# A change to a kernel

A Trainium2 kernel in raw Bass. Each change is traced through the code before it is run; then its result is given, and at the end why.

## The inputs

The reference program's inputs, by name, type and shape:

~~~text
x: float32 [128, 64, 128]
ctx_1024: float32 [128, 64, 128]
mask_BxSxS2_bf1: bool [128, 64, 64]
g_xattn: float32 [4]
g_ffn: float32 [4]
L0_xattn_Wq: float32 [128, 1024]
L0_xattn_Wk: float32 [128, 1024]
L0_xattn_Wv: float32 [128, 1024]
L0_xattn_Wo: float32 [1024, 128]
L0_ffn_W_sw: float32 [128, 8]
L0_ffn_b_sw: float32 [8]
L0_ffn_W1: float32 [8, 128, 512]
L0_ffn_b1: float32 [8, 512]
L0_ffn_W2: float32 [8, 512, 128]
L0_ffn_b2: float32 [8, 128]
L1_xattn_wq: float32 [128, 128]
L1_xattn_bq: float32 [128]
L1_xattn_wk: float32 [128, 128]
L1_xattn_bk: float32 [128]
L1_xattn_wv: float32 [128, 128]
L1_xattn_bv: float32 [128]
L1_xattn_wo: float32 [128, 128]
L1_xattn_bo: float32 [128]
L1_ffn_w1: float32 [512, 128]
L1_ffn_b1: float32 [512]
L1_ffn_w2: float32 [128, 512]
L1_ffn_b2: float32 [128]
L2_xattn_Wq: float32 [128, 128]
L2_xattn_bq: float32 [128]
L2_xattn_Wk: float32 [128, 128]
L2_xattn_bk: float32 [128]
L2_xattn_Wv: float32 [128, 128]
L2_xattn_bv: float32 [128]
L2_xattn_Wo: float32 [128, 128]
L2_xattn_bo: float32 [128]
L2_ffn_router_kernel_DE: float32 [128, 8]
L2_ffn_kernel_gating_EDF: float32 [8, 128, 256]
L2_ffn_kernel_up_EDF: float32 [8, 128, 256]
L2_ffn_kernel_down_EFD: float32 [8, 256, 128]
L3_xattn_Wq: float32 [128, 128]
L3_xattn_bq: float32 [128]
L3_xattn_Wk: float32 [128, 128]
L3_xattn_bk: float32 [128]
L3_xattn_Wv: float32 [128, 128]
L3_xattn_bv: float32 [128]
L3_xattn_Wo: float32 [128, 128]
L3_xattn_bo: float32 [128]
L3_ffn_Wg: float32 [128, 8]
L3_ffn_W1: float32 [8, 128, 512]
L3_ffn_b1: float32 [8, 512]
L3_ffn_W2: float32 [8, 512, 128]
L3_ffn_b2: float32 [8, 128]
~~~

## The kernel

This version passes the check below. Parts that the changes do not touch are left out, as marked.

~~~python
from contextlib import ExitStack
import numpy as np
import concourse.bass as bass
from concourse import mybir
P = 128
ALU = mybir.AluOpType
ACT = mybir.ActivationFunctionType
F32 = mybir.dt.float32
BF16 = mybir.dt.bfloat16
U8 = mybir.dt.uint8
I32 = mybir.dt.int32
U32 = mybir.dt.uint32
AX = mybir.AxisListType
BATCH, SEQ, D = 128, 64, 128
# ... lines 15 to 19 left out
FF = 512
# ... lines 21 to 31 left out
C_IDENT, C_TRI, C_ONES, C_JMASK, C_ECOL, C_BLK, C_ITEM = 0, 128, 256, 384, 388, 396, 412
C_AMASK = C_ITEM + TOP2_TILES
C_TOKEN = C_AMASK + 8
C_COLS = C_TOKEN + TILES
# ... lines 36 to 56 left out
    def live(self, s):
        return self.i is not None or 0 <= self.t - s < self.items
    def par(self, s, buffers=2):
        return (self.t - s) % buffers
    def item(self, s):
        return self.t - s if self.i is None else self.i * self.unroll + (self.t - s)
    def done(self, s):
        if self.i is None:
            return max(0, min(self.t - s + 1, self.items))
        if s not in self.counts:
            self.counts[s] = self.eng.to_reg(self.i * self.unroll + (self.t - s + 1))
        return self.counts[s]
# ... lines 69 to 83 left out
def wait(eng, sem, count):
    if not (isinstance(count, int) and count <= 0):
        eng.wait_ge(sem, count)
class Phase:
# ... lines 88 to 98 left out
    def sb(self, name, shape, dt=F32):
        return self.ctx.enter_context(self.nc.sbuf_tensor(f"{self.name}_{name}", shape, dt))
    def ps(self, name, shape, dt=F32):
        return self.ctx.enter_context(self.nc.psum_tensor(f"{self.name}_{name}", shape, dt))
# ... lines 103 to 107 left out
def load_inputs(nc, g, t):
    with ExitStack() as ctx:
# ... lines 110 to 114 left out
        def _(sp):
            sp.dma_start(gates_raw[:, 0:4], t["g_xattn"].partition_broadcast(P)).then_inc(gates_in, 16)
            sp.dma_start(gates_raw[:, 4:8], t["g_ffn"].partition_broadcast(P)).then_inc(gates_in, 16)
            sp.dma_start(g.const[:, :], t["consts"]).then_inc(loaded, 16)
# ... lines 119 to 125 left out
        def _(dve):
# ... lines 127 to 131 left out
            nc.vector.tensor_copy(g.const_bf[:, :], g.const[:, 0:384]).then_inc(tanh_done, 1)
class Head:
# ... lines 134 to 136 left out
        self.term = ph.sb("term", [P, 2, 2, D])
# ... lines 138 to 146 left out
    def combine(self, nc, pool, t, s):
        g, par, n = self.g, t.par(s), t.done(s)
# ... lines 149 to 157 left out
        nc.gpsimd.tensor_tensor(self.term[:, 0, :, :], self.term[:, 0, :, :], self.term[:, 1, :, :], ALU.add).then_inc(self.partly, 1)
        wait(pool, self.partly, n)
        nc.gpsimd.tensor_tensor(xs, xs, self.term[:, 0, :, :], ALU.add).then_inc(self.combined, 1)
# ... lines 161 to 185 left out
        T, E, V = TILES, EXPERTS, nc.vector
# ... lines 187 to 189 left out
        done = [0]
# ... lines 191 to 256 left out
class Router:
    def __init__(self, ph, g, w, bias, kind, slots, tiles):
        self.g, self.w, self.bias, self.kind, self.slots, self.tiles = g, w, bias, kind, slots, tiles
# ... lines 260 to 271 left out
        self.chosen, self.before, self.of_batch = ph.sb("chosen", wide, BF16), ph.sb("before", [P, EXPERTS], BF16), ph.sb("of_batch", [P, EXPERTS])
# ... lines 273 to 284 left out
    def load(self, sp):
        sp.dma_start(self.w_s[:, :], self.w).then_inc(self.w_in, 16)
        if self.bias is not None:
            sp.dma_start(self.bias_s[:, :], self.bias.partition_broadcast(P)).then_inc(self.w_in, 16)
# ... lines 289 to 300 left out
    def totals(self, nc, dve):
        nc.vector.tensor_reduce(self.of_batch[:, :], self.chosen[:, :, :].rearrange("p t e -> p e t"), AX.X, ALU.add).then_inc(
# ... lines 303 to 360 left out
    def dve(self, nc, dve, t, s, updated, n_updated, read, n_read):
        g, k, V = self.g, self.tiles, nc.vector
# ... lines 363 to 395 left out
        if batch3:
# ... lines 397 to 402 left out
            for c in range(self.ks):
# ... lines 404 to 409 left out
                then(V.tensor_reduce(self.best[:, :], self.cand[:, :, :], AX.X, ALU.max), *link())
# ... lines 411 to 440 left out
def beats(t, first, n):
    return max(0, min(t - first + 1, n))
def attention_split(nc, g, name, gate_col, wq, bq, wk, bk, wv, bv, wo, bo, kind, mask=None, head=None, stream=None, router=None, weights=None, out=None):
    ITEMS = TILES // 2
    SCALE = float(1.0 / np.sqrt(np.float32(8)))
    HIDE = float(2.0 ** 100)
    folded, stable = kind == "masked", kind == "stable"
    STAT, NORM, TURN, PROJ = 1, 2, 3, 4
    SCORE, PROB, OUT, STREAM = (5, 6, 7, 8) if stable else (5, 7, 8, 9)
    SLOTS_QK, SLOTS_CTX = 4, 8
    LAST = STREAM + 1
    with ExitStack() as ctx:
        ph = Phase(nc, ctx, name)
        head = head and Head(ph, g, head)
        tail = router and Router(ph, g, *router, 2)
        weigh = weights and Weigh(ph, g, weights)
        wq_s, wk_s, wv_s = ph.sb("wq", [P, D]), ph.sb("wk", [P, D]), ph.sb("wv", [P, D])
        wo_s = ph.sb("wo", [P, 2, D]) if folded else ph.sb("wo", [P, D])
        bq_s, bk_s, bq_scaled = ph.sb("bq", [P, 1]), ph.sb("bk", [P, 1]), ph.sb("bq_scaled", [P, 1])
        bk_masked = ph.sb("bk_masked", [P, 4])
        bv_s, bv_three, bo_s = ph.sb("bv", [P, 1]), ph.sb("bv_three", [P, 3]), ph.sb("bo", [1, D])
        bias, bias_rest = ph.sb("bias", [3, 2, D]), ph.sb("bias_rest", [3, 2, D])
        bias_part, bias_rows = ph.sb("bias_part", [3, 3, 2, D], BF16), ph.sb("bias_rows", [3, 2, D], BF16)
# ... lines 464 to 467 left out
        xn, xn_t = ph.sb("xn", [P, 2, 2, D]), ph.sb("xn_t", [P, 2, 256])
        q_t, k_t = ph.sb("q_t", [P, SLOTS_QK, 256]), ph.sb("k_t", [P, SLOTS_QK, 256])
        q_m = ph.sb("q_m", [P, SLOTS_QK, 4, 256])
        k_m = None if stable else ph.sb("k_m", [P, SLOTS_QK, 4, 256])
        val = ph.sb("val", [P, 2, 2, 16, 2, 9])
        prob_t = ph.sb("prob_t", [P, 2, 4, 512])
        soft = ph.sb("soft", [P, 2, 4, 512]) if stable else None
        if not stable:
            top, rest = ph.sb("top", [P, 4, 8]), ph.sb("top_rest", [P, 4, 8])
            split, top_d = ph.sb("split", [P, 4, 4, 8], BF16), ph.sb("top_d", [P, 2, 8, P], BF16)
        recip, ctx_out = ph.sb("recip", [P, 2, 16]), ph.sb("ctx_out", [P, 2, 2, D])
        ctx_out_t = None if folded else ph.sb("ctx_out_t", [P, 2, 2, 2, 64])
        if mask is not None:
            mask_raw = ph.sb("mask_raw", [P, 2, TILES, 64], U8)
            hide = ph.sb("hide", [P, 2, TILES, 64], BF16)
        X, Z = ph.ps("X", [P, 4, 512]), ph.ps("Z", [P, 4, 512])
# ... lines 484 to 492 stand in the diff
            "weights_in cleared widened bias_filled bias_copied bias_chained ready hidden stats_part stats_done eps_done rstd_done xn_done xv_filled xv_drained qk_filled q_ready qk_drained "
            "scored s_filled top_done hi_done rest_done mid_done split_done top_filled diag_done p_filled relu_done plus_done log_done prob_done joined "
            "o_filled recip_done o_drained turned_filled turned_drained wo_filled wo_drained ranks_filled ranks_drained")
        ctx_in = [ph.sem(f"ctx_in{k}") for k in range(SLOTS_CTX)]
        q_masked = [ph.sem(f"q_masked{k}") for k in range(SLOTS_QK)]
        x_in = [ph.sem(f"x_in{k}") for k in range(8)] if stream is not None else None
        x_stored = ph.sem("x_stored")
        block = ctx.enter_context(nc.Block(no_gpsimd_drain=True))
        ident = g.const[:, C_IDENT:C_IDENT + P]
        ones_bf = g.const_bf[0:3, C_ONES:C_ONES + P]
        LOADED = 16 * (8 + 3 * folded)
        T0 = STREAM
        DEPTH = LAST + 5 if tail else LAST
        XV_BEATS, TURNED_FROM = ITEMS + PROB - TURN, T0 + 2 if folded else OUT
        TURNED_BEATS = (ITEMS + (T0 + 2 if tail else OUT)) - TURNED_FROM
        RANKS_BEATS = ITEMS + 1
        def turns(t):
            return (not folded and t.live(OUT)) or (tail and t.live(T0 + 2))
        def ranks(t):
            return tail and (t.live(T0 + 3) or tail.batch(t, T0 + 4))
# ... lines 513 to 515 left out
        def _(sp):
            def tokens(a, s, t):
                return a[t.item(s) * 2 * P:t.item(s) * 2 * P + 2 * P].rearrange("(t p) d -> p t d", p=P)
            def step(t):
# ... lines 520 to 523 left out
                if t.live(2):
                    wait(sp, xv_filled, beats(t.t - 10 + PROB, TURN, XV_BEATS) if t.t >= 10 else 0)
                    slot = t.par(2, SLOTS_CTX)
                    sp.dma_start(ctx_t[:, slot, :], g.ctx_t[:, t.item(2) * 256:t.item(2) * 256 + 256]).then_inc(ctx_in[slot], 16)
                if t.live(PROJ):
                    slot, before = t.par(PROJ, SLOTS_QK), PROJ + SLOTS_QK
                    sp.wait_ge(cleared, 1)
                    wait(sp, qk_drained if stable else q_ready, t.done(PROJ))
# ... lines 532 to 534 left out
                if t.live(STREAM + 1) and out is not None:
                    wait(sp, wo_drained, t.done(STREAM + 1))
                    sp.dma_start(tokens(out, STREAM + 1, t), g.x[:, t.item(STREAM + 1) * 2:t.item(STREAM + 1) * 2 + 2, :]).then_inc(x_stored, 16)
# ... lines 538 to 544 left out
            if folded:
                sp.dma_start(bias[:, 0, :], bv.partition_broadcast(3)).then_inc(weights_in, 16)
                sp.dma_start(bias[:, 1, :], bo.partition_broadcast(3)).then_inc(weights_in, 16)
                for h in range(2):
                    sp.dma_start(wo_s[64 * h:64 * h + 64, :, :], wo).then_inc(weights_in, 16)
                for h in range(2):
                    sp.dma_start(mask_raw[:, h, :, :], mask[h]).then_inc(weights_in, 16)
            else:
                sp.dma_start(bv_s[:, :], bv.unsqueeze(1)).then_inc(weights_in, 16)
                sp.dma_start(bo_s[:, :], bo.unsqueeze(0)).then_inc(weights_in, 16)
                sp.dma_start(wo_s[:, :], wo).then_inc(weights_in, 16)
            if tail:
                tail.load(sp)
            for t in range(2, ITEMS + STREAM + 1):
# ... lines 559 to 564 left out
        def _(pool):
            def step(t):
                if folded:
                    wait(pool, scored, t.done(SCORE))
                    tail.scatter(nc, pool, t, T0)
                if t.live(NORM):
                    wait(pool, stats_done, t.done(NORM))
                    nc.gpsimd.tensor_tensor(var_eps[:, t.par(NORM), :], mv[:, t.par(NORM), :, 1], g.eps[:, 0:2], ALU.add).then_inc(eps_done, 1)
                if tail:
                    tail.add_eps(nc, pool, t, T0 + 1)
                if t.live(NORM):
                    wait(pool, eps_done, t.done(NORM))
                    nc.gpsimd.tensor_tensor(rstd[:, t.par(NORM), :], var_eps[:, t.par(NORM), :], g.neg_half[:, 0:2],
                                            ALU.pow).then_inc(rstd_done, 1)
                if tail:
                    tail.root(nc, pool, t, T0 + 1)
                if head and t.live(1):
                    head.combine(nc, pool, t, 1)
                if stable:
                    wait(pool, o_filled, t.done(OUT))
                    tail.scatter(nc, pool, t, T0)
            def clear():
                nc.gpsimd.memset(q_m[:, :, :, :], 0.0).then_inc(cleared, 1)
                if folded:
                    pool.wait_ge(weights_in, LOADED)
                    nc.gpsimd.tensor_scalar(hide[:, 1, :, :], mask_raw[:, 1, :, :], HIDE, -HIDE, ALU.mult, ALU.add).then_inc(hidden, 1)
            for t in range(ITEMS + (T0 + tail.depth() if tail else NORM + 1) - 1):
# ... lines 592 to 599 left out
        def _(dve):
            V = nc.vector
            def prepare():
# ... lines 603 to 605 left out
                if not stable:
                    V.memset(split[:, :, :, :], 0.0)
                    V.memset(minus_ones[:, :], -1.0)
                dve.wait_ge(weights_in, LOADED)
                V.tensor_scalar(bq_scaled[:, :], bq_s[:, :], SCALE, None, ALU.mult)
                V.tensor_tensor(bk_masked[:, :], g.const[:, C_JMASK:C_JMASK + 4], bk_s[:, :].broadcast_to([P, 4]), ALU.mult)
                if not folded:
                    V.tensor_copy(bv_three[:, :], bv_s[:, :].broadcast_to([P, 3])).then_inc(widened, 1)
                    dve.wait_ge(bias_filled, 1)
                    V.memset(bias[:, 0, :], 0.0)
                    V.tensor_copy(bias[:, 1, :], X[0:3, 1, 0:D]).then_inc(bias_copied, 1)
                    dve.wait_ge(bias_copied, 1)
                V.tensor_copy(bias_part[:, 0, :, :], bias[:, :, :]).then_inc(bias_chained, 1)
                dve.wait_ge(bias_chained, 1)
                V.tensor_tensor(bias_rest[:, :, :], bias[:, :, :], bias_part[:, 0, :, :], ALU.subtract).then_inc(bias_chained, 1)
                dve.wait_ge(bias_chained, 2)
                V.tensor_copy(bias_part[:, 1, :, :], bias_rest[:, :, :]).then_inc(bias_chained, 1)
                dve.wait_ge(bias_chained, 3)
                V.tensor_tensor(bias_part[:, 2, :, :], bias_rest[:, :, :], bias_part[:, 1, :, :], ALU.subtract).then_inc(bias_chained, 1)
                dve.wait_ge(bias_chained, 4)
                V.tensor_scalar(bias[:, :, :], bias_part[:, 0, :, :], g.const[0:3, C_IDENT:C_IDENT + 1], None, ALU.mult).then_inc(bias_chained, 1)
                dve.wait_ge(bias_chained, 5)
                V.scalar_tensor_tensor(bias_rest[:, :, :], bias_part[:, 1, :, :], g.const[0:3, C_IDENT + 1:C_IDENT + 2], bias[:, :, :],
                                       ALU.mult, ALU.add).then_inc(bias_chained, 1)
                dve.wait_ge(bias_chained, 6)
                V.scalar_tensor_tensor(bias_rows[:, :, :], bias_part[:, 2, :, :], g.const[0:3, C_IDENT + 2:C_IDENT + 3], bias_rest[:, :, :],
                                       ALU.mult, ALU.add).then_inc(ready, 1)
                if folded:
# ... lines 634 to 636 left out
            def update(t):
                if t.live(STREAM):
                    wait(dve, wo_filled, t.done(STREAM))
                    xs = g.x[:, t.item(STREAM) * 2:t.item(STREAM) * 2 + 2, :]
                    V.scalar_tensor_tensor(xs, WO, g.gate[:, gate_col:gate_col + 1], xs,
                                           ALU.mult, ALU.add).then_inc(wo_drained, 1)
            def statistics(t):
                if t.live(STAT):
                    if head:
                        wait(dve, head.combined, t.done(STAT))
                    if x_in:
                        wait(dve, x_in[t.par(STAT, 8)], reused(t, STAT, 8))
                    for tile in range(2):
                        last = V.bn_stats(st[:, t.par(STAT), tile, :], g.x[:, t.item(STAT) * 2 + tile, :])
                    last.then_inc(stats_part, 1)
                    wait(dve, stats_part, t.done(STAT))
                    for tile in range(2):
                        last = V.bn_aggr(mv[:, t.par(STAT), tile, :], st[:, t.par(STAT), tile, :])
# ... lines 655 to 661 stand in the diff
                                           mv[:, t.par(NORM), tile, 0:1], rstd[:, t.par(NORM), tile:tile + 1], ALU.subtract, ALU.mult)
                last.then_inc(xn_done, 1)
            def step(t):
                n = t.done(SCORE)
                if t.live(SCORE) and not stable:
                    wait(dve, s_filled, n)
                    V.tensor_reduce(top[:, :, :].rearrange("p r a -> p (r a)"), X[:, :, :].rearrange("p r (a k) -> p (r a) k", k=64),
                                    AX.X, ALU.max).then_inc(top_done, 1)
# ... lines 670 to 674 left out
                    V.tensor_copy(split[:, :, 1, :], rest[:, :, :]).then_inc(mid_done, 1)
                    wait(dve, mid_done, n)
                    V.tensor_tensor(split[:, :, 2, :], rest[:, :, :], split[:, :, 1, :], ALU.subtract).then_inc(split_done, 1)
                if t.live(PROB) and stable:
                    for r in range(4):
                        wait(dve, relu_done, 4 * t.done(PROB) - 3 + r)
# ... lines 681 to 688 stand in the diff
                    V.tensor_tensor(ctx_out[:, t.par(OUT), :, :].rearrange("p b (h c) -> p b h c", c=8), o[:, :, :, 0:8],
                                    recip[:, :, :].unsqueeze(3).broadcast_to([P, 2, 16, 8]), ALU.mult).then_inc(o_drained, 1)
                if ranks(t):
                    if stable or not t.live(SCORE):
                        wait(dve, ranks_filled, beats(t.t, T0 + 3, RANKS_BEATS))
                    else:
                        wait(dve, top_filled, n)
                    if tail.batch(t, T0 + 4):
                        last = tail.read_counts(nc, RANKS[:, 64:128])
                    if t.live(T0 + 3):
                        last = tail.read_scores(nc, t, T0, RANKS[:, 0:16])
                    last.then_inc(ranks_drained, 1)
                if t.live(SCORE) and not stable:
                    if not ranks(t):
# ... lines 703 to 718 stand in the diff
                    prepare()
                    dve.wait_ge(ready, 1)
                step(Step(dve, ITEMS, t))
            if weigh:
                weigh.vector(nc, dve, tail)
        @block.scalar
        def _(act):
            if stable:
                nc.scalar.preload_act_table_set("natural_log_exp_and_others")
            def step(t):
                n = t.done(PROB)
                if t.live(PROB):
                    for r in range(4):
                        if r == 0:
                            wait(act, p_filled, n)
                        if stable:
                            nc.scalar.activation(soft[:, t.par(PROB), r, :], Z[:, r, :], ACT.Relu, scale=-1.0).then_inc(relu_done, 1)
                        else:
                            nc.scalar.activation(prob_t[:, t.par(PROB), r, :], Z[:, r, :], ACT.Exp).then_inc(prob_done, 1)
                if t.live(PROJ):
                    wait(act, qk_filled, t.done(PROJ))
                    nc.scalar.activation(k_t[:, t.par(PROJ, SLOTS_QK), :], QK[:, 256:512], ACT.Identity, bias=bk_s[:, :])
                    last = nc.scalar.activation(q_t[:, t.par(PROJ, SLOTS_QK), :], QK[:, 0:256], ACT.Identity, bias=bq_scaled[:, :], scale=SCALE)
                    if not stable:
                        last.then_inc(q_ready, 1)
                        for j in range(4):
                            last = nc.scalar.activation(k_m[:, t.par(PROJ, SLOTS_QK), j, :], QK[:, 256:512], ACT.Identity,
                                                        bias=bk_masked[:, j:j + 1], scale=g.const[:, C_JMASK + j:C_JMASK + j + 1])
                    last.then_inc(qk_drained, 1)
                if t.live(PROB) and stable:
                    sf = soft[:, t.par(PROB), :, :].rearrange("p r n -> p (r n)")
                    wait(act, relu_done, 4 * n)
                    nc.scalar.activation(sf, sf, ACT.Ln, bias=g.const[:, C_ONES:C_ONES + 1]).then_inc(log_done, 1)
                if t.live(TURN) or t.live(PROB):
                    wait(act, xv_filled, beats(t.t, TURN, XV_BEATS))
                    if t.live(TURN):
                        last = nc.scalar.copy(xn_t[:, t.par(TURN), :], XV[:, 0:256])
                    if t.live(PROB):
                        for b in range(2):
                            rows = slice(64 * b, 64 * b + 64)
                            last = nc.scalar.copy(val[rows, t.par(PROB), :, :, b, 0:8],
                                                  XV[rows, 256:512].rearrange("p (t h c) -> p t h c", t=2, c=8))
                    last.then_inc(xv_drained, 1)
                if t.live(PROB) and stable:
                    wait(act, log_done, n)
                    nc.scalar.activation(sf, sf, ACT.Exp, scale=-1.0).then_inc(prob_done, 1)
                if turns(t):
                    wait(act, turned_filled, beats(t.t, TURNED_FROM, TURNED_BEATS))
                    if not folded and t.live(OUT):
                        last = nc.scalar.copy(ctx_out_t[:, t.par(OUT), :, :, :].rearrange("p t b q -> p b t q"),
                                              TURNED[:, 0:256].rearrange("p (b t q) -> p b t q", b=2, t=2))
                    if tail and t.live(T0 + 2):
                        last = nc.scalar.copy(tail.xn_t[:, t.par(T0 + 2), :, :], TURNED[:, 256:512].rearrange("p (k n) -> p k n", n=P))
                    last.then_inc(turned_drained, 1)
            for t in range(ITEMS + DEPTH - 1):
                if t == 4:
                    act.wait_ge(ready, 1)
                step(Step(act, ITEMS, t))
            if weigh:
                weigh.scalar(nc, act)
        @block.tensor
        def _(pe):
            def bias_of_output():
                if not folded:
                    pe.wait_ge(weights_in, LOADED)
                    pe.wait_ge(widened, 1)
                    nc.tensor.matmul(X[0:3, 1, 0:D], bv_three[:, :], wo_s[:, :], start=True, stop=False)
                    nc.tensor.matmul(X[0:3, 1, 0:D], g.const[0:1, C_ONES:C_ONES + 3], bo_s[:, :], start=False, stop=True).then_inc(bias_filled, 1)
            def scores_read(t):
                if not stable:
                    wait(pe, top_done, t.done(SCORE))
            def bank_read(t, r):
                if stable:
                    wait(pe, plus_done, 4 * t.done(PROB) - 3 + r)
# ... lines 793 to 808 stand in the diff
                                for r in range(4):
                                    rows = slice(32 * r, 32 * r + 32)
                                    nc.tensor.matmul(Z[64 * b:64 * b + 64, r, 256 * tile:256 * tile + 256], minus_ones[rows, :],
                                                     top_d[rows, t.par(PROB), 4 * tile:4 * tile + 4, 64 * b:64 * b + 64],
                                                     start=tile == 0, stop=False)
                    for tile in range(2):
                        for b in range(2):
                            for r in range(4):
                                rows = slice(32 * r, 32 * r + 32)
                                seq = slice(128 * tile + 64 * b, 128 * tile + 64 * b + 64)
                                last = nc.tensor.matmul(Z[64 * b:64 * b + 64, r, 256 * tile:256 * tile + 256], k_t[rows, slot, seq],
                                                        q_m[rows, slot, :, seq], start=stable and tile == 0, stop=tile == 1 and not folded)
                    if not folded:
                        last.then_inc(p_filled, 1)
                if t.live(SCORE) and not stable:
                    slot = t.par(SCORE, SLOTS_QK)
                    if t.live(STREAM + 1):
                        wait(pe, wo_drained, t.done(STREAM + 1))
                    else:
                        wait(pe, diag_done, t.done(SCORE + 1))
                    wait(pe, turned_drained, beats(t.t - 1, TURNED_FROM, TURNED_BEATS))
                    for tile in range(2):
                        for b in range(2):
                            for r in range(4):
                                rows = slice(32 * r, 32 * r + 32)
                                seq = slice(128 * tile + 64 * b, 128 * tile + 64 * b + 64)
                                last = nc.tensor.matmul(X[64 * b:64 * b + 64, r, 256 * tile:256 * tile + 256], q_t[rows, slot, seq],
                                                        k_m[rows, slot, :, seq], start=tile == 0, stop=tile == 1 and not folded)
                        if folded and tile == 0:
                            last.then_inc(scored, 1)
                    if not folded:
                        last.then_inc(s_filled, 1)
                if folded and t.live(PROB):
                    for tile in range(2):
                        for r in range(4):
                            last = nc.tensor.matmul(Z[:, r, 256 * tile:256 * tile + 256], g.const_bf[:, C_IDENT:C_IDENT + P],
                                                    hide[:, 1, 2 * t.item(PROB) + tile, :].unsqueeze(1).broadcast_to([P, 4, 64]),
                                                    start=False, stop=tile == 1)
                    last.then_inc(p_filled, 1)
                if folded and t.live(SCORE):
                    if t.t == SCORE:
                        pe.wait_ge(hidden, 2)
                    for tile in range(2):
                        for r in range(4):
                            last = nc.tensor.matmul(X[:, r, 256 * tile:256 * tile + 256], g.const_bf[:, C_IDENT:C_IDENT + P],
                                                    hide[:, 0, 2 * t.item(SCORE) + tile, :].unsqueeze(1).broadcast_to([P, 4, 64]),
                                                    start=False, stop=tile == 1)
# ... lines 856 to 869 stand in the diff
                            last = nc.tensor.transpose(XV[:, P * tile:P * tile + P], xn[:, t.par(TURN), tile, :], ident)
                    if t.live(PROB):
                        if folded:
                            nc.tensor.matmul(XV[:, 256:512], ones_bf, bias_rows[:, 0, :].unsqueeze(1).broadcast_to([3, 2, D]),
                                             start=True, stop=False)
                        for tile in range(2):
                            last = nc.tensor.matmul(XV[:, 256 + P * tile:256 + P * tile + P], ctx_t[:, t.par(PROB, SLOTS_CTX), P * tile:P * tile + P],
                                                    wv_s[:, :], start=not folded, stop=not folded or tile == 1)
                    last.then_inc(xv_filled, 1)
# ... lines 879 to 897 stand in the diff
                            wait(pe, ranks_drained, beats(t.t - 1, T0 + 3, RANKS_BEATS))
                    if t.live(T0 + 3):
                        last = tail.score(nc, pe, t, T0, RANKS[:, 0:16])
                    if tail.batch(t, T0 + 4):
                        wait(pe, tail.chosen_done, t.batches(T0 + 4, tail.nb))
                        last = tail.count(nc, pe, t, T0, RANKS[:, 64:128])
                    last.then_inc(ranks_filled, 1)
                if t.live(SCORE) and not stable:
                    wait(pe, split_done, t.done(SCORE))
                    nc.tensor.matmul(TOP, split[:, :, :, :].rearrange("p r s a -> p (r s a)"), g.const_bf[:, C_IDENT:C_IDENT + P],
                                     start=True, stop=True).then_inc(top_filled, 1)
# ... lines 909 to 914 stand in the diff
                            last = nc.tensor.transpose(TURNED[:, P * b:P * b + P], ctx_out[:, t.par(OUT), b, :], ident)
                    if tail and t.live(T0 + 2):
                        last = tail.transpose(nc, pe, t, T0, TURNED[:, 256:512])
                    last.then_inc(turned_filled, 1)
            def stream_out(t):
                if t.live(STREAM):
                    if not stable and t.live(SCORE):
# ... lines 922 to 927 stand in the diff
                        for tile in range(2):
                            nc.tensor.matmul(WO[:, tile, :], ones_bf, bias_rows[:, 1, :], start=True, stop=False)
                        for c in range(2):
                            for b in range(2):
                                for tile in range(2):
                                    rows = slice(64 * tile, 64 * tile + 64)
                                    last = nc.tensor.matmul(WO[64 * b:64 * b + 64, tile, :], ctx_out[rows, t.par(STREAM), b, c:P:2],
                                                            wo_s[rows, c, :], start=False, stop=c == 1)
                    else:
                        nc.tensor.matmul(WO, ones_bf, bias_rows[:, 1, :].unsqueeze(1).broadcast_to([3, 2, D]), start=True, stop=False)
                        for tile in range(2):
                            last = nc.tensor.matmul(WO[:, tile, :], ctx_out_t[:, t.par(STREAM), tile, :, :].rearrange("p b q -> p (b q)"),
                                                    wo_s[:, :], start=False, stop=tile == 1)
# ... lines 941 to 948 left out
def attention_wide(nc, g, t_in, router, dropped, later):
    ITEMS, DEPTH = TILES, 8
    SCALE = 1.0 / 8.0
    with ExitStack() as ctx:
        ph = Phase(nc, ctx, "l0")
        tail = Router(ph, g, *router, 1)
        wq_s, wk_s = ph.sb("wq", [P, 8, P]), ph.sb("wk", [P, 8, P])
        wv_s, wo_s = ph.sb("wv", [P, 2, 512]), ph.sb("wo", [P, 2, 8, D])
# ... lines 957 to 959 left out
        xn, xn_t = ph.sb("xn", [P, 2, D]), ph.sb("xn_t", [P, 2, P])
# ... lines 961 to 966 left out
        S, O = ph.ps("S", [P, 2, 8, 64]), ph.ps("O", [P, 2, 8, 64])
# ... lines 968 to 971 left out
        mixed = ph.sb("mixed", [P, 2, D])
# ... lines 973 to 975 left out
        tail.slots_clear = (filled_first, 16 * FILLS)
# ... lines 977 to 986 left out
        ident = g.const[:, C_IDENT:C_IDENT + P]
# ... lines 988 to 993 left out
        def _(sp):
# ... lines 995 to 998 left out
            sp.dma_start(wo_s[:, 0, :, :], wo_v).then_inc(weights_in, 16)
            sp.dma_start(wo_s[0:64, 1, :, :], wo_v[64:128]).then_inc(weights_in, 16)
            sp.dma_start(wo_s[64:128, 1, :, :], wo_v[0:64]).then_inc(weights_in, 16)
# ... lines 1002 to 1041 left out
        def _(dve):
# ... lines 1043 to 1046 left out
            nc.vector.tensor_copy(top[:, 0, 0:2], g.const[:, 0:2]).then_inc(ready, 1)
            tail.prepare(nc, dve)
            def step(t):
# ... lines 1050 to 1054 left out
                if t.live(5):
                    wait(dve, prob_ready, n5)
                    nc.vector.tensor_reduce(total[:, :, :], prob[:, t.par(5, 4), :, :, :], AX.X, ALU.add).then_inc(total_done, 1)
                    wait(dve, total_done, n5)
                    nc.vector.reciprocal(recip[:, t.par(5), :, :], total[:, :, :]).then_inc(recip_done, 1)
                if t.live(4):
                    wait(dve, s_filled, n4)
                    nc.vector.tensor_reduce(top[:, :, :], S[:, :, :, :], AX.X, ALU.max).then_inc(top_done, 1)
# ... lines 1063 to 1222 left out
def experts(nc, g, name, slots, rows, w1, b1, w2, b2, kind, gate_col, last=False):
    dynamic, gated = kind == "silu", kind == "relu"
    ITEMS = TOP2_TILES if dynamic else SLOT_TILES
    DEPTH, XS = 5, 4
    FC = 2 if dynamic else 4
    C = ERF_C if kind == "gelu" else 1.0
    XN, TOKEN, FIRST, LOGITS = (c - (R_XN if dynamic else 0) for c in (R_XN, R_TOKEN, R_FIRST, R_LOGITS))
    with ExitStack() as ctx:
# ... lines 1231 to 1243 left out
        X, Y, H = ph.ps("X", [P, 512]), ph.ps("Y", [P, 512]), ph.ps("H", [P, 4, 512])
# ... lines 1245 to 1314 left out
        def _(dve):
# ... lines 1316 to 1318 left out
            def step(t):
# ... lines 1320 to 1330 left out
                if t.live(3) and gated:
                    wait(dve, soft_ready, n3)
                    V.tensor_reduce(by[:, t.par(3), :], soft[:, t.par(3, XS), :, :], AX.X, ALU.add).then_inc(summed, 1)
# ... lines 1334 to 1349 left out
                if t.live(1):
                    wait(dve, xt_filled, n1)
                    V.tensor_copy(xs_t[:, t.par(1), :], X[:, :]).then_inc(xt_drained, 1)
# ... lines 1353 to 1363 left out
                    if gated:
                        wait(dve, shifted, t.done(2))
                        V.tensor_reduce(top[:, :], xs[:, b, :, LOGITS:LOGITS + EXPERTS], AX.X, ALU.max).then_inc(topped, 1)
# ... lines 1367 to 1384 left out
        def _(act):
            def step(t):
                n2, n3 = t.done(2), t.done(3)
                if t.live(2):
# ... lines 1389 to 1391 left out
                    for c in range(FC):
# ... lines 1393 to 1396 left out
                        else:
                            wait(act, b1_ready, n2)
                            nc.scalar.activation(hid[:, t.par(2), c, :], H[:, c, :], ACT.Gelu if kind == "gelu" else ACT.Relu,
                                                 bias=b1_scaled[:, t.par(2), c:c + 1], scale=C).then_inc(h_drained[c], 1)
# ... lines 1401 to 1438 left out
def bitlinear_ffn(nc, g, t_in):
    ITEMS, DEPTH, RING = TILES // 2, 12, 8
    gate_col = 5
    with ExitStack() as ctx:
# ... lines 1443 to 1459 left out
        pre, term = ph.sb("pre", [P, 2, 2, FF]), ph.sb("term", [P, 2, D])
        XT, H = ph.ps("XT", [P, 512]), ph.ps("H", [P, 2, FF])
        HT, Y, W = ph.ps("HT", [P, 8, P]), ph.ps("Y", [P, 512]), ph.ps("W", [P, 512])
# ... lines 1463 to 1469 left out
        V = nc.vector
# ... lines 1471 to 1521 left out
        def _(dve):
# ... lines 1523 to 1551 left out
            def step(t):
                if t.live(8):
                    wait(dve, hid_done, t.done(8))
                    V.tensor_reduce(big[:, t.t % 4, 2:4], hid[:, t.par(8, 4), :, :], AX.X, ALU.max, apply_absolute_value=True).then_inc(h_big, 1)
# ... lines 1556 to 1597 left out
                if t.live(11):
                    wait(dve, y_read, t.done(11))
                    xs = g.x[:, t.item(11) * 2:t.item(11) * 2 + 2, :]
                    V.tensor_tensor(xs, xs, term[:, :, :], ALU.add).then_inc(y_added, 1)
# ... lines 1602 to 1604 left out
        def _(act):
            act.wait_ge(ready, 1)
            def step(t):
# ... lines 1608 to 1614 left out
                if t.live(10):
                    wait(act, ht_filled, t.done(10))
                    nc.scalar.activation(hq_t[:, t.par(10), :, :], HT[:, :, :], ACT.Identity, bias=neg_magic[:, :]).then_inc(ht_drained, 1)
# ... lines 1618 to 1636 left out
        def _(pe):
            pe.wait_ge(w_summed, 1)
            nc.tensor.matmul(W[:, 0:2], g.const[:, C_ONES:C_ONES + P], w_sum[:, :], start=True, stop=True).then_inc(w_totalled, 1)
# ... lines 1640 to 1672 left out
def build(nc, t, out):
    with ExitStack() as ctx:
# ... lines 1675 to 1677 left out
        g.const = ctx.enter_context(nc.sbuf_tensor("const_table", [P, C_COLS], F32))
# ... lines 1679 to 1684 left out
        def sb(name, shape, dt=F32):
            return ctx.enter_context(nc.sbuf_tensor(name, shape, dt))
# ... lines 1687 to 1753 left out
~~~

## The check

Each version is built for the chip and then run in the instruction-level simulator with its race detector on. The run must end, and the outputs must be finite and agree with the reference within bounds. A version can fail by a data race, a semaphore race, a deadlock, NaN or inf, wrong values, a read of memory that it has not written, or a refusal by the build. The simulator fills memory that was never written with NaN and refuses most reads of bytes that still belong to an earlier tile.

## Change 1, to the kernel above

~~~diff
--- before.py
+++ after.py
@@ -484,9 +484,11 @@
         if weigh:
             weigh.tot = X[:, 0, 0:EXPERTS]
         QK = X[:, 0, :] if stable else Z[:, 0, :]
-        XV = Z[:, 1, :]
-        TOP, RANKS, TURNED = X[:, 0, 0:P], X[:, 3 if stable else 0, 256:384], X[:, 3 if folded else 2, :]
-        WO = X[:, 1:3, 0:P] if folded else X[:, 1, 0:256].rearrange("p (t d) -> p t d", t=2)
+        XV = X[:, 1, :] if stable else Z[:, 1, :]
+        O = X[:, 2, :] if stable else Z[:, 2, :]
+        TOP, RANKS = X[:, 0, 0:P], X[:, 3 if stable else 0, 256:384]
+        TURNED = X[:, 0 if stable else 3 if folded else 2, :]
+        WO = X[:, 1:3, 0:P] if folded else X[:, 3 if stable else 1, 0:256].rearrange("p (t d) -> p t d", t=2)
         (weights_in, cleared, widened, bias_filled, bias_copied, bias_chained, ready, hidden, stats_part, stats_done, eps_done, rstd_done, xn_done, xv_filled, xv_drained, qk_filled, q_ready, qk_drained,
          scored, s_filled, top_done, hi_done, rest_done, mid_done, split_done, top_filled, diag_done, p_filled, relu_done, plus_done, log_done, prob_done, joined,
          o_filled, recip_done, o_drained, turned_filled, turned_drained, wo_filled, wo_drained, ranks_filled, ranks_drained) = ph.sems(
@@ -655,7 +657,7 @@
                     last.then_inc(stats_done, 1)
             def normalise(t):
                 wait(dve, rstd_done, t.done(NORM))
-                if not t.live(OUT if stable else SCORE):
+                if not t.live(PROB if stable else SCORE):
                     wait(dve, xv_filled, beats(t.t - 1, TURN, XV_BEATS))
                 for tile in range(2):
                     last = V.tensor_scalar(xn[:, t.par(NORM), tile, :], g.x[:, t.item(NORM) * 2 + tile, :],
@@ -681,8 +683,13 @@
                         V.tensor_scalar(prob_t[:, t.par(PROB), r, :], Z[:, r, :], 0.0, None, ALU.max).then_inc(plus_done, 1)
                 if folded:
                     statistics(t)
+                if stable:
+                    if t.live(NORM):
+                        normalise(t)
+                    statistics(t)
+                    update(t)
                 if t.live(OUT):
-                    o = Z[:, 2, 0:288].rearrange("p (h b c) -> p b h c", b=2, c=9)
+                    o = O[:, 0:288].rearrange("p (h b c) -> p b h c", b=2, c=9)
                     wait(dve, o_filled, t.done(OUT))
                     V.reciprocal(recip[:, :, :], o[:, :, :, 8]).then_inc(recip_done, 1)
                     wait(dve, recip_done, t.done(OUT))
@@ -703,16 +710,19 @@
                         wait(dve, top_filled, n)
                     V.tensor_tensor(top_d[:, t.par(SCORE), :, :], TOP.unsqueeze(1).broadcast_to([P, 8, P]),
                                     g.const[:, C_AMASK:C_AMASK + 8].unsqueeze(2).broadcast_to([P, 8, P]), ALU.mult).then_inc(diag_done, 1)
-                update(t)
+                if not stable:
+                    update(t)
+                if stable:
+                    tail.dve(nc, dve, t, T0, wo_drained, t.done(T0), ranks_drained, beats(t.t, T0 + 3, RANKS_BEATS))
                 if t.live(PROB) and stable:
                     wait(dve, plus_done, 4 * t.done(PROB))
                     wait(dve, prob_done, t.done(PROB))
                     V.tensor_tensor(soft[:, t.par(PROB), :, :], soft[:, t.par(PROB), :, :], prob_t[:, t.par(PROB), :, :], ALU.add).then_inc(joined, 1)
-                if t.live(NORM):
+                if t.live(NORM) and not stable:
                     normalise(t)
-                if not folded:
+                if not folded and not stable:
                     statistics(t)
-                if tail:
+                if tail and not stable:
                     tail.dve(nc, dve, t, T0, wo_drained, t.done(T0), ranks_drained, beats(t.t, T0 + 3, RANKS_BEATS))
             for t in range(ITEMS + DEPTH - 1):
                 if t == 3:
@@ -793,16 +803,16 @@
                 else:
                     wait(pe, prob_done, 4 * t.done(PROB) - 3 + r)
             def step(t):
-                wait(pe, xv_drained, beats(t.t - 1, TURN, XV_BEATS))
-                wait(pe, o_drained, t.done(OUT + 1))
+                if not stable:
+                    wait(pe, xv_drained, beats(t.t - 1, TURN, XV_BEATS))
+                    wait(pe, o_drained, t.done(OUT + 1))
                 if t.live(PROB):
                     slot = t.par(PROB, SLOTS_QK)
                     wait(pe, q_masked[slot], 4 * reused(t, PROB, SLOTS_QK))
-                    if not t.live(OUT + 1):
-                        if stable:
-                            wait(pe, plus_done, 4 * t.done(PROB + 1))
-                        else:
-                            wait(pe, diag_done, t.done(PROB))
+                    if stable:
+                        wait(pe, plus_done, 4 * t.done(PROB + 1))
+                    elif not t.live(OUT + 1):
+                        wait(pe, diag_done, t.done(PROB))
                     if not stable:
                         for tile in range(2):
                             for b in range(2):
@@ -856,14 +866,21 @@
                     last.then_inc(s_filled, 1)
                 if t.live(PROJ):
                     wait(pe, ctx_in[t.par(PROJ, SLOTS_CTX)], reused(t, PROJ, SLOTS_CTX))
-                    if not stable:
+                    if stable:
+                        wait(pe, qk_drained, t.done(PROJ + 1))
+                        wait(pe, turned_drained, beats(t.t - 1, TURNED_FROM, TURNED_BEATS))
+                        wait(pe, xv_drained, beats(t.t - 1, TURN, XV_BEATS))
+                    else:
                         bank_read(t, 0)
                     nc.tensor.matmul(QK[:, 256:512], wk_s[:, :], ctx_t[:, t.par(PROJ, SLOTS_CTX), :], start=True, stop=True)
                     nc.tensor.matmul(QK[:, 0:256], wq_s[:, :], xn_t[:, t.par(PROJ), :], start=True, stop=True).then_inc(qk_filled, 1)
                 if stable:
                     stream_out(t)
                 if t.live(TURN) or t.live(PROB):
-                    bank_read(t, 1)
+                    if stable:
+                        wait(pe, xv_drained, beats(t.t - 1, TURN, XV_BEATS))
+                    else:
+                        bank_read(t, 1)
                     if t.live(TURN):
                         wait(pe, xn_done, t.done(TURN))
                         for tile in range(2):
@@ -879,19 +896,24 @@
                 if t.live(OUT):
                     if not stable and not t.live(PROB):
                         wait(pe, prob_done, 4 * t.done(OUT))
-                    if stable and not t.live(TURN):
+                    if stable:
+                        wait(pe, o_drained, t.done(OUT + 1))
                         wait(pe, joined, t.done(OUT))
-                    bank_read(t, 2)
+                        wait(pe, xv_drained, beats(t.t - 1, TURN, XV_BEATS))
+                    else:
+                        bank_read(t, 2)
                     term = soft if stable else prob_t
                     for h in range(16):
                         for tile in range(2):
                             col = 256 * tile + 64 * (h % 4)
-                            last = nc.tensor.matmul(Z[64 * tile:64 * tile + 64, 2, 18 * h:18 * h + 18], term[:, t.par(OUT), h // 4, col:col + 64],
+                            last = nc.tensor.matmul(O[64 * tile:64 * tile + 64, 18 * h:18 * h + 18], term[:, t.par(OUT), h // 4, col:col + 64],
                                                     val[:, t.par(OUT), tile, h, :, :].rearrange("p b c -> p (b c)"), start=True, stop=True)
                     last.then_inc(o_filled, 1)
                 if not stable:
                     stream_out(t)
                 if ranks(t):
+                    if stable:
+                        wait(pe, wo_drained, t.done(STREAM))
                     if stable or not t.live(SCORE):
                         wait(pe, turned_drained, beats(t.t - 1, TURNED_FROM, TURNED_BEATS))
                         if not t.live(STREAM):
@@ -909,6 +931,8 @@
                 if turns(t):
                     if not ranks(t) and (stable or not t.live(SCORE)):
                         wait(pe, turned_drained, beats(t.t - 1, TURNED_FROM, TURNED_BEATS))
+                    if stable:
+                        wait(pe, qk_drained, t.done(PROJ))
                     if not folded and t.live(OUT):
                         wait(pe, o_drained, t.done(OUT))
                         for b in range(2):
@@ -922,6 +946,8 @@
                         scores_read(t)
                     else:
                         wait(pe, wo_drained, t.done(STREAM + 1))
+                        if stable:
+                            wait(pe, ranks_drained, beats(t.t - 1, T0 + 3, RANKS_BEATS))
                         if not folded:
                             wait(pe, turned_drained, beats(t.t - 1, TURNED_FROM, TURNED_BEATS))
                     if folded:
~~~

### Trace

1. Hunks in order.
   - Views: for stable, XV moves Z1→X1, O moves Z2→X2, TURNED moves X2→X0 (beside QK) and WO moves X1→X3 cols 0:256 (beside RANKS, cols 256:384). Z becomes scores only.
   - `normalise`: the `xv_filled` guard now depends on `live(PROB)`.
   - DVE step: for stable, `normalise`, `statistics` and `update` come before OUT, and `o` reads through O.
   - DVE tail: `tail.dve` comes before the `joined` add.
   - PE top: the `xv_drained`/`o_drained` waits are dropped for stable, and the `plus_done` wait becomes unconditional.
   - PROJ: waits on `qk_drained`, `turned_drained`, `xv_drained`.
   - XV: waits on `xv_drained`. OUT: waits on `o_drained`, `joined`, `xv_drained`.
   - Ranks: adds `wo_drained`. Turns: adds `qk_drained`. Stream_out: adds `ranks_drained`.

2. Constants for stable: TURN=3, PROJ=4, PROB=6, OUT=7, STREAM=T0=8. PE order per beat is Z scores, QK (X0), WO (X3), XV (X1), O (X2), RANKS (X3), TURNED (X0).

3. X0, two users. QK at t=10 waits `qk_drained` 6 and `turned_drained` through beat 9, so ACT has read both old contents. TURNED at t=10 waits `qk_drained, t.done(PROJ)` = 7, which is this beat's QK. `turned_drained` of beat 9 comes from the ranks or turns branch. In late beats without PROJ the count is capped at ITEMS. X0 is ordered by these waits.

4. X3, two users. WO at t=12 waits `wo_drained, t.done(STREAM + 1)` and the new `ranks_drained, beats(t.t - 1, ...)`. RANKS at t=12 waits `wo_drained, t.done(STREAM)` = 5, so DVE has read WO before a RANKS start clears bits in the bank. The Trainium skill's PSUM page says bits are cleared over the whole bank and data is kept; no WO group is open then. X3 holds.

5. X2. O at t=8 waits `o_drained, t.done(OUT + 1)` = 1, the DVE read of beat 7. The reads `term` and `val` need `joined` = 2 and `xv_drained` through beat 7, where item 1's `val` was copied at t-1 = 7. Both waits are present.

6. Z. At t=7 the scores wait `plus_done` 4. Each plus op waits `relu_done` for its bank, so ACT and DVE have both left all four banks. Closed by `wait(pe, plus_done, 4 * t.done(PROB + 1))`.

7. xn reuse. At t=6 DVE writes xn slot 0 (item 4), last read by PE's transpose of item 2 at beat 5. With PROB live, DVE has waited `relu_done` 1; that relu waited `p_filled` of beat 6, which follows beat 5's transposes in PE order, and the Trainium skill's TensorE page says matmuls complete in program order. At t=5 the explicit `xv_filled, beats(4)` covers it. No hole remains there.

8. Could the new DVE order deadlock? At t=11: plus needs PE scores; `normalise` needs Pool's rstd, fed by `stats_done` of beat 10; `update` needs WO, whose PE waits are on beat 10 drains; OUT needs O, which needs `joined` of beat 10; ranks needs `wo_drained` of this beat, already issued in `update`. `joined` needs Exp, which follows ACT's XV drain, and XV needs `xn_done` from beat 10. Every edge points to an earlier beat or an earlier place in the beat. The bodies of `tail.dve` and `tail.scatter` are left out, but on the printed lines no cycle forms.

9. X1, the new home of XV, has another user that the diff does not touch. `bias_of_output` for non-folded kinds writes `X[0:3, 1, 0:D]`, bank X1 cols 0:128 on quadrant 0, and increments `bias_filled`. DVE's `prepare` waits `bias_filled` and reads it: `V.tensor_copy(bias[:, 1, :], X[0:3, 1, 0:D])`. Before the change, X1's next writer was WO at t=8, ordered through ACT's `ready` wait at t=4, the q path and the scores. Now the next writer is XV's transpose at t=3, `XV[:, P * tile:P * tile + P]`, cols 0:256 of X1. What orders it?

10. Run PE at t=3. The XV wait is `xv_drained, beats(2, 3, ...)` = 0, so no instruction. Then `wait(pe, xn_done, t.done(TURN))` = 1. DVE reaches `xn_done` 1 in its step 2, as NORM=2. DVE calls `prepare()` only at `if t == 3:`, after step 2. So `xn_done` 1 says nothing about the copy of the bias. PROJ, PROB and OUT are not live at t=3. In the printed step no wait on `bias_copied` or `ready` precedes the transpose.

11. Where `bias_of_output()` is called is left out (lines 941 to 948). If it is called before PE's step 3, the transposes follow it on PE while DVE's copy of X1 may still be running or not begun. DVE is also held by the memset of `bias[:, 0, :]` before that copy, so the window is real. ACT's beat-3 read of XV in X1 could also meet DVE's copy in the same bank and quadrant, which the skill's PSUM page counts as a collision.

12. If it is called at t=4 instead, the bias matmul writes X1 cols 0:128 while ACT's beat-3 copy `XV[:, 0:256]` may still be reading. Its own waits, `weights_in` and `widened`, do not include `xv_drained`. `widened` is set inside `prepare`, which follows DVE step 2 and says nothing of ACT. That too is unordered.

13. Only a PE wait for `ready` or `bias_copied` between that call and step 3 would close it, and no printed line holds one. ACT's matching wait stands at t=4, too late for beat 3.

14. Remaining places. `weigh.tot` uses X0, where TURNED lies only when stable. All new operands are PSUM views on PE, DVE or ACT; none goes to Pool or DMA. WO's rearranged view has 256 fp32, within one bank.

15. Weighing: the steady-state rotation of X0, X2, X3 and Z is ordered by the added waits and no cycle appears. The fault met first is at start-up, in X1: the bias product and XV now share columns 0:128, and `xn_done` 1 precedes `prepare`. Forecast: the race detector reports an unordered access to bank X1 around beat 3. Doubt remains because the call's surroundings are left out.

Verdict before the run: it fails with a data race (chance of passing: 30 in 100).

### Result

The version failed with a data race.

~~~text
PsumBankConflict: PSUM bank conflict (core 0): PE WRITE(l3_X) and the earlier Activation READ(l3_X) both use PSUM bank 1, partitions 0-31, and nothing orders them: the earlier instruction is Activation instruction #1941 and engine PE is only synchronized with Activation instructions through #1940.
Prior Instruction I-37226 : ACT TensorCopy wait:S[l3_xv_filled]>=1 out=[dt.float32@l3_xn_t_set:[[512, 128], [1, 256]]] in=[dt.float32@l3_X_set+512:[[2048, 128], [1, 256]]]  update:S[l3_xv_drained]++1
Current Instruction I-37847 :  PE Matmult wait:S[l3_widened]>=1 out=[dt.float32@l3_X_set+512:[[2048, 3], [1, 128]]] in=[dt.float32@l3_wo_set:[[128, 128], [1, 128]], dt.float32@l3_bv_three_set:[[3, 128], [1, 3]]] start_tensor_calc=True stop_tensor_calc=False tile_size=(128, 32) tile_position=(0, 0) 
~~~

## Trying a fix

Step 12 found it: the PE matmul behind `widened` >= 1 writes X bank 1 while ACT #1941, the beat-3 `XV[:, 0:256]` read, is unordered; PE knows ACT through #1940. `bias_of_output` must wait for `xv_drained` 1 when stable. Step 11's later transposes already follow `xn_done` 2.

~~~diff
--- before.py
+++ after.py
@@ -793,4 +793,6 @@
                     pe.wait_ge(weights_in, LOADED)
                     pe.wait_ge(widened, 1)
+                    if stable:
+                        pe.wait_ge(xv_drained, 1)
                     nc.tensor.matmul(X[0:3, 1, 0:D], bv_three[:, :], wo_s[:, :], start=True, stop=False)
                     nc.tensor.matmul(X[0:3, 1, 0:D], g.const[0:1, C_ONES:C_ONES + 3], bo_s[:, :], start=False, stop=True).then_inc(bias_filled, 1)
~~~

The bias matmul now follows ACT's beat-3 read, and DVE's copy follows through `bias_filled`. Beat 4's transposes need `xn_done` 2, issued after `prepare`. The message shows the first XV filled before the bias product, so ACT can supply the count without it and no cycle should form. The steady-state waits recount cleanly; left-out router and weigher code remains the risk, including a second fault hidden by this one. Chance of passing: 86 in 100.

The patched version passed the check.

The run bears out the cause and the forecast; the patched version was not run on a chip. The added wait cures the fault: PE now writes the product after ACT has read XV. It gives up the overlap of that product with ACT's first copy and keeps the whole change. The run also shows that the count comes without the product, so no cycle arises. The pass shows no other fault that this check sees.

## Why change 1 failed

The deciding rule, that two engines' accesses to one bank and 32-partition quadrant must be ordered, is in the message and in the Trainium skill's PSUM page. That page has colliding reads mostly return wrong data with an error, so on a chip the values that ACT copies could be wrong if the two overlap (not run).

In the passing kernel XV was `Z[:, 1, :]`, so ACT's copy and the product used different banks.

The trace in hindsight. The forecast before the first run was right. Step 12 decided it: it gives the reported pair, conditional on a left-out call site.

Step 13 is false for the call as it stands: "Only a PE wait for `ready` or `bias_copied`". For the reported pair the patched version waits for `xv_drained` at 1; neither named semaphore covers ACT's copy.

Step 15 ranks the wrong pair, "`xn_done` 1 precedes `prepare`": the bias write came after beat 3's transposes. At t=4 PE's transpose waits `xn_done` 2, and DVE gives that after `prepare`, so DVE's copy is ordered.

Steps 11 and 12 rested on left-out lines. The message puts the call after beat 3's transpose, and the patched version's pass agrees: called earlier, PE would wait for a copy of a transpose that it had not issued. The call also precedes beat 4's QK, whose wait for `xv_drained` at 1 would have ordered the reported pair. Step 9's "Now the next writer is XV's transpose at t=3" is therefore false: that transpose precedes the bias write, and the next writer after it is the transpose at t=4. Step 8's deadlock doubt ends with the patched version's pass.

To carry over. When PSUM views move to another bank, list every other user of that bank, including set-up code that names it by literal index, such as `X[0:3, 1, 0:D]`. Check that each is ordered against the new view's reads and writes by other engines in the same 32-partition quadrants.
